# A change to a kernel

A Trainium2 kernel in raw Bass. Each change is traced through the code before it is run; then its result is given, and at the end why.

## The inputs

From the reference program:

~~~python
kernel_name = 'mk_lm_tower_d4_tok_ids256_r4_b9722d'
~~~

The reference program's inputs, by name, type and shape:

~~~text
x: int32 [4, 512]
mask_BSS_b0_1: bool [4, 512, 512]
fside_BSS_rel_dist: float32 [4, 512, 512]
L0_tok_atom_embed: float32 [100, 64]
L0_tok_neighbor_embed: float32 [100, 64]
L0_tok_w_rd: float32 [64]
L0_tok_w1: float32 [128, 64]
L0_tok_b1: float32 [64]
L0_tok_gamma: float32 [64]
L0_tok_beta: float32 [64]
L0_tok_w2: float32 [64, 64]
L0_tok_b2: float32 [64]
L0_attn_Wks: float32 [8, 64, 32]
L0_attn_Wqs: float32 [8, 64, 32]
L0_attn_Wvs: float32 [8, 64, 64]
L0_attn_Wo: float32 [8, 64, 64]
L0_ffn_gate_w: float32 [64, 16]
L0_ffn_gate_b: float32 [16]
L0_ffn_w1: float32 [16, 64, 128]
L0_ffn_b1: float32 [16, 128]
L0_ffn_w2: float32 [16, 128, 64]
L0_ffn_b2: float32 [16, 64]
L0_ffn_gamma: float32 [64]
L0_ffn_beta: float32 [64]
L1_attn_Wq: float32 [64, 64]
L1_attn_Wk: float32 [64, 64]
L1_attn_Wv: float32 [64, 64]
L1_ffn_W_gat: float32 [64, 16]
L1_ffn_att_src: float32 [4, 4]
L1_ffn_att_dst: float32 [4, 4]
L1_ffn_b_gat: float32 [16]
L1_ffn_ln_gamma: float32 [16]
L1_ffn_ln_beta: float32 [16]
L1_ffn_W1: float32 [4, 64, 128]
L1_ffn_b1: float32 [4, 128]
L1_ffn_W2: float32 [4, 128, 64]
L1_ffn_b2: float32 [4, 64]
L1_ffn_edge_index: int32 [2, 262144]
L2_attn_W_qkv: float32 [192, 64]
L2_attn_b_qkv: float32 [192]
L2_attn_kln_w: float32 [16, 1, 4]
L2_attn_kln_b: float32 [16, 1, 4]
L2_attn_vln_w: float32 [16, 1, 4]
L2_attn_vln_b: float32 [16, 1, 4]
L2_attn_W_proj: float32 [64, 64]
L2_attn_b_proj: float32 [64]
L2_ffn_router_w: float32 [8, 64]
L2_ffn_w1: float32 [8, 64, 64]
L2_ffn_b1: float32 [8, 64]
L2_ffn_w2: float32 [8, 64, 64]
L2_ffn_b2: float32 [8, 64]
L3_attn_Q: float32 [8, 32, 64]
L3_attn_K: float32 [8, 32, 64]
L3_attn_VO: float32 [8, 64, 64]
L3_ffn_ln1_w: float32 [64]
L3_ffn_ln2_w: float32 [64]
L3_ffn_wq: float32 [64, 64]
L3_ffn_wk: float32 [32, 64]
L3_ffn_wv: float32 [32, 64]
L3_ffn_wo: float32 [64, 64]
L3_ffn_router_w: float32 [8, 64]
L3_ffn_w1: float32 [8, 170, 64]
L3_ffn_w2: float32 [8, 64, 170]
L3_ffn_w3: float32 [8, 170, 64]
~~~

## The kernel

This version passes the check below. Parts that the changes do not touch are left out, as marked.

~~~python
from contextlib import ExitStack, contextmanager
import numpy as np
import concourse.bass as bass
from concourse import mybir
F32 = mybir.dt.float32
BF16 = mybir.dt.bfloat16
I32 = mybir.dt.int32
F8 = mybir.dt.float8e5
U8 = mybir.dt.uint8
U32 = mybir.dt.uint32
ALU = mybir.AluOpType
ACT = mybir.ActivationFunctionType
AX = mybir.AxisListType
P = 128
B, S, D = 4, 512, 64
NT = B * S // P
# ... lines 17 to 19 left out
LN_EPS = 1e-5
# ... lines 21 to 23 left out
class Signal:
    def __init__(self, ctx, nc, name):
        self.sem = ctx.enter_context(nc.semaphore(name))
        self.count = 0
# ... lines 28 to 30 left out
    def up(self):
        self.k += 1
        return self.s.sem
    def at(self, k):
        return self.i * self.per + (self.start + k) if self.per else self.start + k
def bc(ap, axis, n):
    shape = list(ap.shape)
    shape.insert(axis, n)
    return ap.unsqueeze(axis).to_broadcast(shape)
# ... lines 40 to 42 left out
    at = {}
    a = 0
    for n, w in CONSTS.items():
        at[n] = out[:, a:a + w]
# ... lines 47 to 76 left out
def _program(nc, T, out, ctx):
# ... lines 78 to 81 left out
    vector_done = Signal(ctx, nc, "vector_done")
# ... lines 83 to 85 left out
    PS = ctx.enter_context(nc.psum_tensor("PS", [P, 8, 512], F32))
    PSh = PS[:].rearrange("p b n -> p (b n)").bitcast(BF16).rearrange("p (b n) -> p b n", b=8)
    @contextmanager
    def stage(pe=0, act=0, dve=0, pool=0, trips=1):
# ... lines 90 to 97 left out
            def tallies(i=0):
                return [tally(s, n, i) for s, n in marks]
# ... lines 100 to 106 left out
    X = sb("X", [P, NT, D])
# ... lines 108 to 111 left out
    st = sb("st", [P, 4, NT])
    Cc = sb("Cc", [P, sum(CONSTS.values())])
    C, a = {}, 0
    for n, w in CONSTS.items():
        C[n] = Cc[:, a:a + w]
        a += w
    W = {}
# ... lines 119 to 138 left out
        with stage(pe=NT, act=4) as (block, tallies):
            @block.tensor
            def _(eng):
                pe, _, _, _ = tallies()
                for t in range(NT):
                    cols = slice((t % 4) * P, (t % 4 + 1) * P)
                    if width == 2 * D:
                        nc.tensor.matmul(PS[0:D, t // 4, cols], src[:, t, :], ident, start=True, stop=True)
                        nc.tensor.matmul(PS[D:2 * D, t // 4, cols], src[:, t, :], ident, start=True, stop=True, skip_group_check=True).then_inc(pe.up(), 1)
                    else:
                        nc.tensor.transpose(PS[0:width, t // 4, cols], src[:, t, :], ident).then_inc(pe.up(), 1)
            @block.scalar
            def _(eng):
                pe, act, _, _ = tallies()
                for c in range(4):
                    eng.wait_ge(tensor_done.sem, pe.at(4 * c + 4))
                    nc.scalar.copy(dst[:, c * 512:(c + 1) * 512], PS[0:width, c, :]).then_inc(act.up(), 1)
    def normalised(src, dst, eps=LN_EPS, center=True, gamma=None, beta=None, turned=None, act_fn=None, eps_out=None):
        n = 5 + 3 * center + (gamma is not None) + (beta is not None)
        with stage(act=1 + (act_fn is not None), dve=n - 0) as (block, tallies):
# ... lines 159 to 161 left out
                def step(ins):
                    ins.then_inc(dve.up(), 1)
                    eng.wait_ge(vector_done.sem, dve.at(dve.k))
# ... lines 165 to 182 left out
            def _(eng):
                _, act, dve, _ = tallies()
                eng.wait_ge(vector_done.sem, dve.at(3 + 3 * center))
                nc.scalar.activation(st[:, 3, :], st[:, 2, :], ACT.Sqrt).then_inc(act.up(), 1)
                if act_fn is not None:
                    eng.wait_ge(vector_done.sem, dve.at(n))
                    nc.scalar.activation(dst[:], dst[:], act_fn).then_inc(act.up(), 1)
        if turned is not None:
            transposed(dst, turned, turned.shape[0])
    def projected(srcs, width, dst, bias=None, add=None):
        per_bank = 8
        nb = NT // per_bank
        with stage(pe=NT, dve=nb) as (block, tallies):
            @block.tensor
            def _(eng):
                pe, _, _, _ = tallies()
                for t in range(NT):
                    o = PS[:, t // per_bank, (t % per_bank) * width:(t % per_bank + 1) * width]
                    for j, (s, w) in enumerate(srcs):
                        ins = nc.tensor.matmul(o, s[:, t * P:(t + 1) * P], w(t) if callable(w) else w, start=(j == 0), stop=(j == len(srcs) - 1))
                    ins.then_inc(pe.up(), 1)
# ... lines 204 to 217 left out
        with stage(dve=1) as (block, tallies):
            @block.vector
            def _(eng):
                _, _, dve, _ = tallies()
                nc.vector.tensor_tensor(dst[:], x[:], y[:], ALU.add).then_inc(dve.up(), 1)
    arena = sb("arena", [P, 16384])
    def part(at, shape, dt=F32, rows=P):
# ... lines 225 to 267 left out
    def softmax_attention(nh, G, batch, project, vo_src, vo_of, values, dst, scale, ones=1.0, causal=False, rope=None):
# ... lines 269 to 296 left out
        at = lambda signal, k: base[signal] + k + 1
# ... lines 298 to 464 left out
                v.tensor_scalar(VO[:, :, D:D + 1].rearrange("p a b -> p (a b)"), C["last"].to_broadcast([P, 4]), ones, None, ALU.mult).then_inc(vo_ready.sem, 1)
# ... lines 466 to 596 left out
        at = lambda signal, k: base[signal] + k + 1
# ... lines 598 to 612 left out
            def _(eng):
                for n in LATE:
                    eng.dma_start(W[n][:], held(n)).then_inc(late_in.sem, 16)
# ... lines 616 to 729 left out
                v.tensor_copy(VO[:, :, D:D + 1].rearrange("p a b -> p (a b)"), C["last"].to_broadcast([P, 4])).then_inc(vo_ready.sem, 1)
# ... lines 731 to 768 left out
            def _(eng):
                for n in range(2 * G):
                    eng.wait_ge(heads_normed.sem, at(heads_normed, n))
                    for j in range(2):
                        b = batch(n // 2, j)
                        if 2 * n + j >= 1:
                            eng.wait_ge(heads_added.sem, at(heads_added, 2 * n + j - 1))
                        y = dst[:, b * TB:(b + 1) * TB, :]
                        nc.gpsimd.tensor_tensor(y, y, ON[:, n % 2, j, :].rearrange("p (c d) -> p c d", d=D), ALU.add).then_inc(heads_added.sem, 1)
                eng.wait_ge(heads_added.sem, at(heads_added, 4 * G - 1))
# ... lines 779 to 783 left out
        with stage(pe=1, act=1) as (block, tallies):
            @block.tensor
            def _(eng):
                pe, _, _, _ = tallies()
                for n, (l, r) in enumerate(pairs):
                    ins = nc.tensor.matmul(PS[0:D, 0, n * D:(n + 1) * D], l, r, start=True, stop=True)
                ins.then_inc(pe.up(), 1)
            @block.scalar
            def _(eng):
                pe, act, _, _ = tallies()
                eng.wait_ge(tensor_done.sem, pe.at(1))
                nc.scalar.copy(dst[:, 0:len(pairs) * D], PS[0:D, 0, 0:len(pairs) * D]).then_inc(act.up(), 1)
# ... lines 796 to 798 left out
    L16 = sb("L16", [P, NT, 16])
# ... lines 800 to 820 left out
    def experts(E, T, rows, w1, w2, act_fn, gate, base, dst, b1=None, w3=None, b2=None, store=False, aside=None):
# ... lines 822 to 833 left out
        with nc.Block() as block:
            if aside is not None:
                @block.gpsimd
                def _(eng):
                    aside(eng)
            if store:
                @block.sync
                def _(eng):
                    for b in range(B):
                        eng.wait_ge(out_added.sem, a0 + b + 1)
                        eng.dma_start(out[b].rearrange("(t p) d -> p t d", p=P), dst[:, b * TB:(b + 1) * TB, :]).then_inc(written.sem, 16)
                    eng.wait_ge(written.sem, 16 * B)
# ... lines 846 to 895 left out
            def _(eng):
                for n in range(U + LAG):
                    if n < U:
# ... lines 899 to 905 left out
                        bias = b1(i) if b1 else 0.0
# ... lines 907 to 942 left out
        def step(ins):
            ins.then_inc(folded.sem, 1)
            done[0] += 1
# ... lines 946 to 960 left out
        for level, x, by in ((0, fine_counts, 1024.0), (1, whole_counts, 0.25)):
# ... lines 962 to 965 left out
    def features(w, srcs_T, dst, scale=None, bias=None):
        rows = dst.shape[0]
        with stage(pe=4, act=4) as (block, tallies):
            @block.tensor
            def _(eng):
                pe, _, _, _ = tallies()
                for c in range(4):
                    terms = w(c) if callable(w) else [(w, srcs_T[:, c * S:(c + 1) * S])]
                    for j, (l, r) in enumerate(terms):
                        ins = nc.tensor.matmul(PS[0:rows, c, :], l, r, start=(j == 0), stop=(j == len(terms) - 1))
                    ins.then_inc(pe.up(), 1)
            @block.scalar
            def _(eng):
                pe, act, _, _ = tallies()
                for c in range(4):
                    eng.wait_ge(tensor_done.sem, pe.at(c + 1))
                    nc.scalar.activation(dst[:, c * S:(c + 1) * S], PS[0:rows, c, :], ACT.Identity,
                                         bias=0.0 if bias is None else bias, scale=1.0 if scale is None else scale).then_inc(act.up(), 1)
# ... lines 984 to 991 left out
    R = sb("R", [P, NT, D])
# ... lines 993 to 996 left out
    row = lambda n: W["r_" + n][:]
# ... lines 998 to 1023 left out
    hits = sb("hits", [P, NT])
# ... lines 1025 to 1067 left out
    def opening():
        with nc.Block() as block:
            @block.sync
            def _(eng):
                eng.dma_start(edge_src, T["edges"][0]).then_inc(edges_in.sem, 16)
                eng.dma_start(edge_dst, T["edges"][1]).then_inc(edges_in.sem, 16)
                eng.dma_start(Cc[:], T["consts"]).then_inc(first_in.sem, 16)
                eng.wait_ge(edges_in.sem, 32)
                eng.dma_start(ADJ4, T["adj"]).then_inc(mask_in.sem, 16)
                for b in range(B):
                    eng.dma_start(by_batch(REL, b), by_batch(T["rel"], b)).then_inc(rel_in[b].sem, 16)
                for n in REST:
                    eng.dma_start(W[n][:], held(n)).then_inc(rest_in.sem, 16)
                eng.wait_ge(rest_in.sem, 16 * len(REST))
# ... lines 1082 to 1087 left out
                v.tensor_copy(pickh[:], C["pick"]).then_inc(made.sem, 1)
# ... lines 1089 to 1105 left out
            def _(eng):
# ... lines 1107 to 1133 left out
                def joined(c):
                    tiles = slice(c * 8, (c + 1) * 8)
                    eng.wait_ge(joint_done.sem, c + 1)
                    v.tensor_tensor(Y[:, tiles, :], PS[:, 4 + c, :].rearrange("p (t n) -> p t n", n=D), bc(row("tok_b1"), 1, 8), ALU.add).then_inc(joint_out.sem, 1)
                def tokens(c):
                    tiles = slice(c * 8, (c + 1) * 8)
                    eng.wait_ge(token_done.sem, c + 1)
                    v.tensor_tensor(H[:, tiles, :], PS[:, 4 + c, :].rearrange("p (t n) -> p t n", n=D), bc(row("tok_b2"), 1, 8), ALU.add).then_inc(token_out.sem, 1)
# ... lines 1142 to 1147 left out
                v.tensor_scalar(OH[:], ids[:], C["col"][0:ATOMS], None, ALU.is_equal).then_inc(ids_hot.sem, 1)
# ... lines 1149 to 1170 left out
                v.reduce_sum(st[:, 0, :], Y[:], axis=AX.X).then_inc(spread_out.sem, 1)
                eng.wait_ge(spread_out.sem, 1)
                v.tensor_scalar(st[:, 1, :], st[:, 0, :], 1.0 / D, None, ALU.mult).then_inc(spread_out.sem, 1)
                spell_out(7)
                eng.wait_ge(spread_out.sem, 2)
                v.tensor_tensor(tA[:], Y[:], bc(st[:, 1, :], 2, D), ALU.subtract).then_inc(spread_out.sem, 1)
# ... lines 1177 to 1180 left out
                v.reduce_sum(st[:, 2, :], tB[:], axis=AX.X).then_inc(spread_out.sem, 1)
                eng.wait_ge(spread_out.sem, 5)
                v.tensor_scalar(st[:, 2, :], st[:, 2, :], 1.0 / D, LN_EPS, ALU.mult, ALU.add).then_inc(spread_out.sem, 1)
                spell_out(9)
                eng.wait_ge(rooted.sem, 1)
                v.reciprocal(st[:, 3, :], st[:, 3, :]).then_inc(spread_out.sem, 1)
                eng.wait_ge(spread_out.sem, 7)
                v.tensor_tensor(X[:], tA[:], bc(st[:, 3, :], 2, D), ALU.mult).then_inc(spread_out.sem, 1)
                eng.wait_ge(spread_out.sem, 8)
                v.tensor_tensor(X[:], X[:], bc(row("tok_gamma"), 1, NT), ALU.mult).then_inc(spread_out.sem, 1)
                eng.wait_ge(spread_out.sem, 9)
                v.tensor_tensor(X[:], X[:], bc(row("tok_beta"), 1, NT), ALU.add).then_inc(spread_out.sem, 1)
# ... lines 1193 to 1276 left out
            def _(eng):
# ... lines 1278 to 1287 left out
                def bins_out(m):
                    eng.wait_ge(binned.sem, 2 * m + 2)
                    for e in range(4):
                        own = slice(32 * e, 32 * e + 32)
                        nc.scalar.copy(counted_sets[own, 4 * m:4 * m + 4], PS[own, 6 + m % 2, :].rearrange("p (g n) -> p g n", n=P)[:, :, own]).then_inc(binned_out.sem, 1)
                for b in range(B):
                    eng.wait_ge(near_summed.sem, b + 1)
                    nc.scalar.activation(NF[:, b * S:(b + 1) * S], PS[0:D, b, :], ACT.Identity, bias=0.0, scale=w("w_rd")).then_inc(near_copied.sem, 1)
# ... lines 1296 to 1299 left out
                nc.scalar.activation(st[:, 3, :], st[:, 2, :], ACT.Sqrt).then_inc(rooted.sem, 1)
# ... lines 1301 to 1319 left out
    table_set = Signal(ctx, nc, "table_set")
    idle = sb("idle", [P, 2])
# ... lines 1322 to 1330 left out
        def __init__(self, src, dst, eps=LN_EPS, center=True, gamma=None, beta=None, plus=None):
# ... lines 1332 to 1334 left out
    def entry(norms=(), turned=None, proj=(), gates=None, products=None, scales=(), late=False, aside=None):
# ... lines 1336 to 1350 left out
        with nc.Block() as block:
            if aside is not None:
                @block.gpsimd
                def _(eng):
                    aside(eng)
            if late:
                @block.sync
                def _(eng):
                    eng.wait_ge(late_in.sem, 16 * len(LATE))
            @block.vector
            def _(eng):
                v = nc.vector
                def norm(m, i, q):
                    own, tq = norm_steps[q], quarter(q)
# ... lines 1365 to 1367 left out
                    if i or base > nv[q]:
                        eng.wait_ge(own.sem, base + i)
                    k = i if m.center else i + 2
                    if k == 0:
                        v.reduce_sum(st[:, 0, tq], x, axis=AX.X).then_inc(own.sem, 1)
                    elif k == 1:
                        v.scalar_tensor_tensor(out=tA[:, tq], in0=bc(st[:, 0, tq], 2, D), scalar=-1.0 / D, in1=x, op0=ALU.mult, op1=ALU.add).then_inc(own.sem, 1)
                    elif k == 2:
                        eng.wait_ge(norm_roots[q].sem, root + 1)
                        v.reduce_sum(st[:, 2, tq], tB[:, tq], axis=AX.X).then_inc(own.sem, 1)
                    elif k == 3:
                        eng.wait_ge(norm_roots[q].sem, root + 2)
                        v.reciprocal(st[:, 3, tq], st[:, 3, tq]).then_inc(own.sem, 1)
                    elif k == 4:
                        v.tensor_tensor(m.dst[:, tq], tA[:, tq] if m.center else x, bc(st[:, 3, tq], 2, D), ALU.mult).then_inc(own.sem, 1)
                    elif k == 5 and m.gamma is not None:
                        v.tensor_tensor(m.dst[:, tq], m.dst[:, tq], bc(m.gamma, 1, TB), ALU.mult).then_inc(own.sem, 1)
                    elif k == 6 and m.beta is not None:
                        v.tensor_tensor(m.dst[:, tq], m.dst[:, tq], bc(m.beta, 1, TB), ALU.add).then_inc(own.sem, 1)
                    else:
                        s, l, r = m.plus
                        v.tensor_tensor(s[:, tq], l[:, tq], r[:, tq], ALU.add).then_inc(own.sem, 1)
                def projection(h):
                    eng.wait_ge(quarter_projected.sem, q0 + (2 * h + 2 if single else 4))
                    for j, (_, width, dst, bias) in enumerate(proj):
# ... lines 1393 to 1397 left out
                        else:
                            v.tensor_tensor(d, p, bc(bc(bias, 1, 2), 1, 4), ALU.add).then_inc(projection_out.sem, 1)
                for w_, by in scales:
                    v.tensor_scalar(w_, w_, by, None, ALU.mult).then_inc(weights_scaled.sem, 1)
# ... lines 1402 to 1415 left out
                E, eps = gates
# ... lines 1417 to 1419 left out
                count = list(gv)
# ... lines 1421 to 1499 left out
            def _(eng):
                if norms:
                    nc.scalar.activation(idle[:, 0:1], C["eps"][:, 0:1], ACT.Sqrt).then_inc(table_set.sem, 1)
# ... lines 1503 to 1505 left out
                for k in range(NS + 3):
                    for q in reversed(range(4)):
# ... lines 1508 to 1516 left out
                        if i == energy + 1:
                            eng.wait_ge(norm_steps[q].sem, nv[q] + first[n] + i)
                            nc.scalar.activation(st[:, 3, tq], st[:, 2, tq], ACT.Sqrt, bias=C["eps"][:, 0:1] if m.eps == LN_EPS else C["eps"][:, 1:2], scale=1.0 / D).then_inc(norm_roots[q].sem, 1)
                if gates is not None:
                    nc.scalar.activation(idle[:, 1:2], C["eps"][:, 0:1], ACT.Exp).then_inc(table_set.sem, 1)
# ... lines 1522 to 1527 left out
                for h in range(2):
                    a = slice(8 * h, 8 * h + 8)
                    eng.wait_ge(gate_steps[h].sem, when[h]["apart"])
                    nc.scalar.activation(g2[:, 1, a], g2[:, 0, a], ACT.Exp).then_inc(gate_exps[h].sem, 1)
                    if gates[1] is not None:
                        eng.wait_ge(gate_steps[h].sem, when[h]["rest"])
                        nc.scalar.activation(tB[:, a, 0:gates[0]], tB[:, a, 0:gates[0]], ACT.Exp).then_inc(gate_exps[h].sem, 1)
# ... lines 1535 to 1538 left out
            def _(eng):
# ... lines 1540 to 1578 left out
                for h in range(2):
                    eng.wait_ge(gate_steps[h].sem, gate_steps[h].count)
# ... lines 1581 to 1609 left out
    C4 = 4
    HV, SV = 16, 20
# ... lines 1612 to 1615 left out
    OHd = part(512, [4, C4, P])
    OHsT = part(2560, [2, C4, P // 2]).bitcast(BF16)
    OHdT = part(3072, [2, C4, P // 2]).bitcast(BF16)
    spread = part(3584, [2, C4, 16, SV])
    assert 3584 + 2 * C4 * 16 * SV <= 6144 and 6144 + 2 * COLS <= 12800 and 12800 + COLS <= 15360
    tBf = tB[:].rearrange("p a b -> p (a b)")
    sm = [tBf[:, 256 + 16 * k:272 + 16 * k].rearrange("p (c h) -> p c h", c=C4) for k in range(6)]
    hatt = tBf[:, 384:448].rearrange("p (c v) -> p c v", c=C4)
    masks = sb("masks", [P, 4, C4, 2, 16], BF16)
    masksT = sb("masksT", [P, 2, P], BF16)
    away = sb("away", [P, 16 * (HV + 4)], BF16)
    vals = sb("vals", [P, 2, C4, SV])
    tabS = sb("tabS", [P, 3, HV, NT], BF16)
    tabD = sb("tabD", [P, 3, 4, NT], BF16)
    hn = sb("hn", [P, NT, 16])
    anode = sb("anode", [P, 2, NT, 4])
    peakT = sb("peakT", [8, 16])
    peakB = sb("peakB", [P, 8])
    trips = sb("trips", [P, 1], I32)
    agg = sb("agg", [P, NT, SV])
    sg = sb("sg", [P, 4, NT, 4])
    sl = sb("sl", [P, 2, NT, 4])
    ones8 = sb("ones8", [8, P])
    lone = sb("lone", [P, HV])
    lone_att = sb("lone_att", [P, 4])
    best = sb("best", [P, 8])
    spare = sb("spare", [P, 8])
    whole = sb("whole", [P, 4 * C4], I32)
    parts_i = sb("parts_i", [P, 4, 4 * C4], I32)
    split = Signal(ctx, nc, "keys_split")
    g_tensor = Signal(ctx, nc, "graph_tensor_done")
    g_scalar = Signal(ctx, nc, "graph_scalar_done")
    g_vector = Signal(ctx, nc, "graph_vector_done")
    g_pool = Signal(ctx, nc, "graph_pool_done")
    def leaky(v, out, x):
        return v.scalar_tensor_tensor(out=out, in0=x, scalar=0.2, in1=x, op0=ALU.mult, op1=ALU.max)
    def vector_steps(steps, waits={}):
        with stage(dve=len(steps)) as (block, tallies):
            @block.vector
            def _(eng):
                _, _, dve, _ = tallies()
                for f in steps:
# ... lines 1658 to 1663 stand in the diff
        steps = []
        for k, name in ((0, "g_att_src"), (1, "g_att_dst")):
            steps.append(lambda v, name=name: v.tensor_tensor(R[:, :, 0:16], hn[:], bc(row(name), 1, NT), ALU.mult))
            steps.append(lambda v, k=k: v.reduce_sum(anode[:, k], h4(), axis=AX.X))
        for tab, src, n in ((tabS, hn[:], HV), (tabD, anode[:, 1], 4)):
            src, rest = src.rearrange("p t v -> p v t"), R[:, :, 0:n].rearrange("p t v -> p v t")
            steps.append(lambda v, tab=tab, src=src: v.tensor_copy(tab[:, 0], src))
            steps.append(lambda v, tab=tab, src=src, rest=rest: v.tensor_tensor(rest, src, tab[:, 0], ALU.subtract))
            steps.append(lambda v, tab=tab, rest=rest: v.tensor_copy(tab[:, 1], rest))
            steps.append(lambda v, tab=tab, rest=rest: v.tensor_tensor(rest, rest, tab[:, 1], ALU.subtract))
            steps.append(lambda v, tab=tab, rest=rest: v.tensor_copy(tab[:, 2], rest))
        vector_steps(steps)
    def graph_lone():
        with stage(pe=2, dve=3) as (block, tallies):
            @block.tensor
            def _(eng):
                pe, _, _, _ = tallies()
                for k in range(3):
                    ins = nc.tensor.matmul(PS[:, 1, 0:HV], identh[:, P - 1:P].to_broadcast([P, P]), tabS[:, k, :, NT - 1], start=(k == 0), stop=(k == 2))
                ins.then_inc(pe.up(), 1)
                for b in range(2):
                    ins = nc.tensor.matmul(PS[b * D:(b + 1) * D, 2, 0:NT], bins[:], C["bins"][:, b * NT:(b + 1) * NT], start=True, stop=True, skip_group_check=bool(b))
                ins.then_inc(pe.up(), 1)
            @block.vector
            def _(eng):
                pe, _, dve, _ = tallies()
                eng.wait_ge(tensor_done.sem, pe.at(1))
                nc.vector.tensor_copy(lone[:], PS[:, 1, 0:HV]).then_inc(dve.up(), 1)
                eng.wait_ge(vector_done.sem, dve.at(1))
                nc.vector.tensor_tensor(hatt[:, 0], lone[:], row("g_att_src"), ALU.mult).then_inc(dve.up(), 1)
                eng.wait_ge(tensor_done.sem, pe.at(2))
                nc.vector.tensor_copy(hits[:], PS[:, 2, 0:NT]).then_inc(dve.up(), 1)
        vector_steps([lambda v: v.reduce_sum(lone_att[:], hatt[:, 0].rearrange("p (h e) -> p h e", e=4), axis=AX.X)])
    def counted(eng, n, trips, span, f, base=0):
        a, b, c = trips
        with eng.Fori(0, c) as i:
            with eng.If(i * (a * b * span) + base < n):
                with eng.Fori(0, b) as j:
                    with eng.If(i * (a * b * span) + j * (a * span) + base < n):
                        with eng.Fori(0, a) as k:
                            with eng.If(i * (a * b * span) + j * (a * span) + k * span + base < n):
                                f(i * (a * b) + j * a + k)
    def graph_lists():
        per = 4
        with nc.Block() as block:
            @block.vector
            def _(eng):
                v = nc.vector
                n = eng.value_load(trips[0:1, 0:1], min_val=0, max_val=EPP)
                def f(r):
# ... lines 1714 to 1717 left out
                    v.tensor_copy(spare[:], best[:]).then_inc(drawn.sem, 1)
                    v.match_replace(key, best[:], key, GONE).then_inc(drawn.sem, 1)
                    w(3)
                    v.tensor_copy(drawn_keys[:, at], spare[:]).then_inc(drawn.sem, 1)
                counted(eng, n, (8, 8, 4), 8, f, 8 * AHEAD)
    def graph_peaks():
        vector_steps([lambda v: v.reduce_max(peak[:, 0:4], anode[:, 0].rearrange("p t h -> p h t"), axis=AX.X),
                      lambda v: v.memset(ones8[:], 1.0)])
        with stage(pe=2, dve=4) as (block, tallies):
            @block.tensor
            def _(eng):
                pe, _, dve, _ = tallies()
                nc.tensor.transpose(PS[0:6, 0, 0:P], peak[:, 0:6], ident).then_inc(pe.up(), 1)
                eng.wait_ge(vector_done.sem, dve.at(2))
                nc.tensor.matmul(PS[:, 1, 0:6], ones8[0:6, :], peakT[0:6, 8:14], start=True, stop=True).then_inc(pe.up(), 1)
            @block.vector
            def _(eng):
                pe, _, dve, _ = tallies()
                eng.wait_ge(tensor_done.sem, pe.at(1))
                nc.vector.reduce_max(peakT[0:6, 0:1], PS[0:6, 0, 0:P], axis=AX.X).then_inc(dve.up(), 1)
                eng.wait_ge(vector_done.sem, dve.at(1))
                nc.vector.tensor_scalar(peakT[0:6, 8:14], ident[0:6, 0:6], peakT[0:6, 0:1], None, ALU.mult).then_inc(dve.up(), 1)
                eng.wait_ge(tensor_done.sem, pe.at(2))
                nc.vector.tensor_copy(peakB[:, 0:6], PS[:, 1, 0:6]).then_inc(dve.up(), 1)
                eng.wait_ge(vector_done.sem, dve.at(3))
                nc.vector.tensor_tensor(trips[:], peakB[:, 4:5], peakB[:, 5:6], ALU.max).then_inc(dve.up(), 1)
    VS, PS_, AS, LS = 13, 3, 4, 1
    def one_hots(v, t, par2, par4):
        at = bass.ds(t * C4, C4) if not isinstance(t, int) else slice(t * C4, (t + 1) * C4)
# ... lines 1747 to 1755 left out
        at = bass.ds(i * 16, 16) if not isinstance(i, int) else slice(i * 16, i * 16 + 16)
# ... lines 1757 to 1765 left out
    def graph_zeros(eng):
# ... lines 1767 to 1769 left out
        for a, n, k in ((0, HV, 0), (16 * HV, 4, 1)):
            v.tensor_scalar(away[:, a:a + 16 * n].rearrange("p (v h) -> p v h", h=16), bc(C["own"][:, 16 * k:16 * k + 16], 1, n), NEG, None, ALU.mult).then_inc(zeros_made.sem, 1)
        eng.wait_ge(zeros_made.sem, 6)
    def graph_start():
        with nc.Block() as block:
            @block.tensor
            def _(eng):
                eng.matmul(PS[:, 4, 0:16 * SV], OHd[:, 1, 0, :], spread[:, 0, 0].rearrange("p h v -> p (h v)"),
                           start=True, stop=True, skip_group_check=True).then_inc(g_tensor.sem, LAG * PS_)
            @block.vector
            def _(eng):
                split_keys(eng, nc.vector, 0, 0)
                for k, hot_ in enumerate(one_hots(nc.vector, 0, 0, 0)):
                    hot_().then_inc(first_hots.sem, 1)
                eng.wait_ge(first_hots.sem, 4)
                eng.memset(sm[0], 0.0).then_inc(g_vector.sem, LAG * VS)
            @block.scalar
            def _(eng):
                eng.activation(PS[:, 0:4, 0:16 * (HV + 4)], vals[:, 0, 0, 0:1].unsqueeze(1).to_broadcast([P, 4, 16 * (HV + 4)]), ACT.Copy).then_inc(g_scalar.sem, LAG * AS)
            @block.gpsimd
            def _(eng):
                eng.memset(sm[1], 0.0).then_inc(g_pool.sem, LAG * LS)
    def graph_sums():
        def at(i, s, back, k, per):
# ... lines 1794 to 1800 stand in the diff
                def f(i):
                    for s in range(4):
                        V = lambda back, k: at(i, s, back, k, VS)
                        A = lambda back, k: at(i, s, back, k, AS)
                        eng.wait_ge(g_scalar.sem, A(1, 3))
                        eng.wait_ge(g_vector.sem, V(1, 13))
                        for c in range(C4):
                            nc.tensor.transpose(PSh[:, 5, c * P:(c + 1) * P], OHs[:, s % 2, c], identh[:])
                        nc.tensor.transpose(PSh[:, 5, C4 * P:(C4 + 1) * P], masks[:, s].rearrange("p c k h -> p (c k h)"), identh[:])
                        for c in range(C4):
                            ins = nc.tensor.transpose(PS[:, 6, c * P:(c + 1) * P], OHd[:, s, c], ident)
                        ins.then_inc(g_tensor.sem, 1)
                        eng.wait_ge(g_pool.sem, at(i, s, 1, 1, LS))
                        for c in range(C4):
                            ins = nc.tensor.matmul(PS[:, 4, 0:16 * SV], OHd[:, (s - 3) % 4, c], spread[:, (s - 3) % 2, c].rearrange("p h v -> p (h v)"),
                                                   start=False, stop=False, skip_group_check=True)
# ... lines 1817 to 1830 left out
            def _(eng):
                def f(i):
                    for s in range(4):
                        eng.wait_ge(g_tensor.sem, at(i, s, 0, 1, PS_))
                        nc.scalar.copy(masksT[:, s % 2], PSh[:, 5, C4 * P:(C4 + 1) * P]).then_inc(g_scalar.sem, 1)
                        nc.scalar.copy(OHsT[:, s % 2], PSh[:, 5, 0:C4 * P].rearrange("p (c n) -> p c n", n=P)).then_inc(g_scalar.sem, 1)
                        nc.scalar.copy(OHdT[:, s % 2], PS[:, 6, :].rearrange("p (c n) -> p c n", n=P)).then_inc(g_scalar.sem, 1)
                        eng.wait_ge(g_vector.sem, at(i, s, 0, 9, VS))
                        nc.scalar.activation(vals[:, (s - 1) % 2, :, HV:SV], sm[5], ACT.Exp).then_inc(g_scalar.sem, 1)
                trip(eng, f)
            @block.sync
            def _(eng):
                for n in LAST:
                    eng.dma_start(W[n][:], held(n)).then_inc(last_in.sem, 16)
                eng.wait_ge(last_in.sem, 16 * len(LAST))
            @block.gpsimd
            def _(eng):
                def f(i):
                    for s in range(4):
                        eng.wait_ge(g_vector.sem, at(i, s, 0, 1, VS))
                        eng.wait_ge(g_tensor.sem, at(i, s, 1, 2, PS_))
                        m = masks[:, (s - 2) % 4, :, 1].unsqueeze(3).to_broadcast([P, C4, 16, SV])
                        x = vals[:, (s - 2) % 2].unsqueeze(2).to_broadcast([P, C4, 16, SV])
                        nc.gpsimd.tensor_tensor(spread[:, (s - 2) % 2], m, x, ALU.mult).then_inc(g_pool.sem, 1)
                trip(eng, f)
            @block.vector
            def _(eng):
                v = nc.vector
                def f(i):
                    for s in range(4):
                        k = [0]
                        def own():
                            eng.wait_ge(g_vector.sem, at(i, s, 0, k[0], VS))
                        def step(ins):
                            ins.then_inc(g_vector.sem, 1)
                            k[0] += 1
# ... lines 1867 to 1870 left out
                        feats = x[:, :, 0:HV].rearrange("p c (h e) -> p c h e", e=4)
# ... lines 1872 to 1874 left out
                        x = vals[:, (s - 1) % 2]
                        step(v.reduce_max(x, PS[:, 0:C4, 0:16 * (HV + 4)].rearrange("p c (v h) -> p c v h", h=16), axis=AX.X))
                        own()
                        step(v.tensor_tensor(hatt, x[:, :, 0:HV], bc(row("g_att_src"), 1, C4), ALU.mult))
                        step(v.tensor_tensor(sm[2], x[:, :, HV:SV], bc(peakB[:, 0:4], 1, C4), ALU.add))
                        own()
                        step(v.reduce_sum(sm[1], hatt.rearrange("p c (h e) -> p c h e", e=4), axis=AX.X))
                        step(leaky(v, sm[4], sm[2]))
                        own()
                        step(v.tensor_tensor(sm[1], sm[1], x[:, :, HV:SV], ALU.add))
                        own()
                        step(leaky(v, sm[3], sm[1]))
                        own()
                        step(v.tensor_tensor(sm[5], sm[3], sm[4], ALU.subtract))
                        if s == 2:
                            split_keys(eng, v, i + 1, i * 9 + 9)
                        eng.wait_ge(g_tensor.sem, at(i, s, 0, 2, PS_))
                        for hot_ in one_hots(v, i * 4 + (s + 1), (s + 1) % 2, (s + 1) % 4):
# ... lines 1893 to 1898 stand in the diff
        graph_peaks()
        graph_lone()
# ... lines 1901 to 1970 stand in the diff
    def channel_norm(Z, gamma, beta, eps=1e-5):
        z = Z[:].rearrange("p t (h d) -> p (t h) d", d=4)
        a4 = tA[:].rearrange("p t (h d) -> p (t h) d", d=4)
        b4 = tB[:].rearrange("p t (h d) -> p (t h) d", d=4)
        with stage(act=1, dve=11) as (block, tallies):
            @block.vector
            def _(eng):
                _, act, dve, _ = tallies()
                v = nc.vector
                def step(ins):
                    ins.then_inc(dve.up(), 1)
                    eng.wait_ge(vector_done.sem, dve.at(dve.k))
                step(v.reduce_sum(chan[:, 0, :], z, axis=AX.X))
                step(v.tensor_scalar(chan[:, 0, :], chan[:, 0, :], 0.25, None, ALU.mult))
                step(v.tensor_tensor(a4, z, bc(chan[:, 0, :], 2, 4), ALU.subtract))
                step(v.tensor_tensor(b4, a4, a4, ALU.mult))
                step(v.reduce_sum(chan[:, 1, :], b4, axis=AX.X))
# ... lines 1988 to 1995 left out
            def _(eng):
                _, act, dve, _ = tallies()
                eng.wait_ge(vector_done.sem, dve.at(6))
                nc.scalar.activation(chan[:, 2, :], chan[:, 1, :], ACT.Sqrt).then_inc(act.up(), 1)
    chan = sb("chan", [P, 3, NT * 16])
    def l2_attn():
# ... lines 2002 to 2004 left out
        with stage(pe=1, dve=1) as (block, tallies):
            @block.tensor
            def _(eng):
                pe, _, _, _ = tallies()
                for b in range(B):
                    for t in range(TB):
                        ins = nc.tensor.matmul(PS[0:D, 0, b * D:(b + 1) * D], Y[:, b * TB + t, :], R[:, b * TB + t, :], start=(t == 0), stop=(t == TB - 1))
                ins.then_inc(pe.up(), 1)
            @block.vector
            def _(eng):
                pe, _, dve, _ = tallies()
                eng.wait_ge(tensor_done.sem, pe.at(1))
                nc.vector.tensor_tensor(KVm[:], PS[0:D, 0, 0:B * D].rearrange("p (b n) -> p b n", n=D), bc(C["heads"][0:D], 1, B), ALU.mult).then_inc(dve.up(), 1)
# ... lines 2018 to 2021 left out
        with stage(act=1, dve=2) as (block, tallies):
            @block.scalar
            def _(eng):
                _, act, _, _ = tallies()
                nc.scalar.activation(Y[:], Y[:], ACT.Gelu).then_inc(act.up(), 1)
            @block.vector
            def _(eng):
                _, act, dve, _ = tallies()
                nc.vector.tensor_tensor(H[:], H[:], X[:], ALU.add).then_inc(dve.up(), 1)
                eng.wait_ge(scalar_done.sem, act.at(1))
                eng.wait_ge(vector_done.sem, dve.at(1))
                nc.vector.tensor_tensor(H[:], H[:], Y[:], ALU.add).then_inc(dve.up(), 1)
# ... lines 2034 to 2064 left out
def laid_out(i):
# ... lines 2066 to 2077 left out
    W = {}
    R = {}
# ... lines 2080 to 2142 left out
~~~

## The check

Each version is built for the chip and then run in the instruction-level simulator with its race detector on. The run must end, and the outputs must be finite and agree with the reference within bounds. A version can fail by a data race, a semaphore race, a deadlock, NaN or inf, wrong values, a read of memory that it has not written, or a refusal by the build. The simulator fills memory that was never written with NaN and refuses most reads of bytes that still belong to an earlier tile.

## Change 1, to the kernel above

~~~diff
--- before.py
+++ after.py
@@ -1658,6 +1658,13 @@
                     f(nc.vector).then_inc(dve.up(), 1)
                     eng.wait_ge(vector_done.sem, dve.at(dve.k))
     zeros_made = Signal(ctx, nc, "zeros_made")
+    last_picks = Signal(ctx, nc, "last_picks")
+    last_exps = Signal(ctx, nc, "last_exps")
+    last_spread = Signal(ctx, nc, "last_spread")
+    last_sums = Signal(ctx, nc, "last_sums")
+    share_steps = Signal(ctx, nc, "share_steps")
+    feature_steps = Signal(ctx, nc, "feature_steps")
+    feature_root = Signal(ctx, nc, "feature_root")
     first_hots = Signal(ctx, nc, "first_one_hots")
     def graph_nodes():
         h4 = lambda: R[:, :, 0:16].rearrange("p t (h e) -> p t h e", e=4)
@@ -1794,7 +1801,7 @@
             return i * (4 * per) + ((s - back + LAG) * per + k)
         def trip(eng, f):
             n = eng.value_load(trips[0:1, 0:1], min_val=0, max_val=EPP)
-            counted(eng, n + 15, (4, 5, 7), 4 * C4, f)
+            counted(eng, n, (4, 5, 7), 4 * C4, f)
         with nc.Block() as block:
             @block.tensor
             def _(eng):
@@ -1893,6 +1900,126 @@
                             step(hot_())
                         assert k[0] == VS
                 trip(eng, f)
+    def graph_end():
+        att4 = lambda n: n[:].rearrange("p c (h e) -> p c h e", e=4)
+        own, alone = R[:, :, 0:16], R[:, :, 16:32]
+        heads = lambda x: x.rearrange("p t (h e) -> p t h e", e=4)
+        up4 = lambda x: x.unsqueeze(3).to_broadcast([P, NT, 4, 4])
+        feats = agg[:, :, 0:HV]
+        extra, mean_beta = sg[:, 2], spare[:, 0:4]
+        s0, s1 = st[:, 0, :], st[:, 1, :]
+        last = lambda n: PS[:, 4, 0:16 * SV].rearrange("p (t v) -> p t v", v=SV)[:, :, n]
+        with nc.Block() as block:
+            @block.tensor
+            def _(eng):
+                def add(t, par):
+                    for c in range(C4):
+                        ins = nc.tensor.matmul(PS[:, 4, 0:16 * SV], OHd[:, t, c], spread[:, par, c].rearrange("p h v -> p (h v)"), start=False, stop=False, skip_group_check=True)
+                    ins.then_inc(last_sums.sem, 1)
+                add(1, 1)
+                eng.wait_ge(last_spread.sem, 1)
+                add(2, 0)
+                eng.wait_ge(last_spread.sem, 2)
+                add(3, 1)
+            @block.gpsimd
+            def _(eng):
+                eng.wait_ge(last_picks.sem, 1)
+                nc.gpsimd.tensor_tensor(spread[:, 0], masks[:, 2, :, 1].unsqueeze(3).to_broadcast([P, C4, 16, SV]), vals[:, 0].unsqueeze(2).to_broadcast([P, C4, 16, SV]), ALU.mult).then_inc(last_spread.sem, 1)
+            @block.scalar
+            def _(eng):
+                eng.wait_ge(share_steps.sem, 8)
+                nc.scalar.activation(sg[:, 1], sg[:, 0], ACT.Exp).then_inc(last_exps.sem, 1)
+                nc.scalar.activation(sl[:, 1], sl[:, 0], ACT.Exp).then_inc(last_exps.sem, 1)
+                eng.wait_ge(last_picks.sem, 9)
+                nc.scalar.activation(vals[:, 1, :, HV:SV], sm[5], ACT.Exp).then_inc(last_exps.sem, 1)
+                nc.scalar.activation(idle[:, 0:1], C["eps"][:, 0:1], ACT.Sqrt).then_inc(table_set.sem, 1)
+                eng.wait_ge(feature_steps.sem, 9)
+                nc.scalar.activation(st[:, 2, :], s1, ACT.Sqrt, bias=C["eps"][:, 0:1], scale=1.0 / 16).then_inc(feature_root.sem, 1)
+            @block.vector
+            def _(eng):
+                v = nc.vector
+                n_pick, n_share, n_feat = [0], [0], [0]
+                def pick(ins):
+                    ins.then_inc(last_picks.sem, 1)
+                    n_pick[0] += 1
+                def picked_():
+                    eng.wait_ge(last_picks.sem, n_pick[0])
+                def share(ins):
+                    ins.then_inc(share_steps.sem, 1)
+                    n_share[0] += 1
+                def shared():
+                    eng.wait_ge(share_steps.sem, n_share[0])
+                def feat(ins):
+                    ins.then_inc(feature_steps.sem, 1)
+                    n_feat[0] += 1
+                    eng.wait_ge(feature_steps.sem, n_feat[0])
+                y, x = vals[:, 0], vals[:, 1]
+                weighted = lambda z: (z[:, :, 0:HV].rearrange("p c (h e) -> p c h e", e=4), z[:, :, HV:SV].unsqueeze(3).to_broadcast([P, C4, 4, 4]))
+                f, by = weighted(y)
+                pick(v.tensor_tensor(f, f, by, ALU.mult))
+                pick(v.reduce_max(x, PS[:, 0:C4, 0:16 * (HV + 4)].rearrange("p c (v h) -> p c v h", h=16), axis=AX.X))
+                d = x[:, :, HV:SV]
+                share(v.tensor_tensor(sg[:, 0], anode[:, 0], anode[:, 1], ALU.add))
+                share(v.tensor_tensor(sg[:, 1], anode[:, 1], bc(peakB[:, 0:4], 1, NT), ALU.add))
+                share(v.tensor_tensor(sl[:, 0], anode[:, 1], bc(lone_att[:], 1, NT), ALU.add))
+                picked_()
+                pick(v.tensor_tensor(hatt, x[:, :, 0:HV], bc(row("g_att_src"), 1, C4), ALU.mult))
+                pick(v.tensor_tensor(sm[2], d, bc(peakB[:, 0:4], 1, C4), ALU.add))
+                shared()
+                share(leaky(v, sg[:, 2], sg[:, 0]))
+                share(leaky(v, sg[:, 3], sg[:, 1]))
+                share(leaky(v, sl[:, 1], sl[:, 0]))
+                picked_()
+                pick(v.reduce_sum(sm[1], hatt.rearrange("p c (h e) -> p c h e", e=4), axis=AX.X))
+                pick(leaky(v, sm[4], sm[2]))
+                shared()
+                share(v.tensor_tensor(sg[:, 0], sg[:, 2], sg[:, 3], ALU.subtract))
+                share(v.tensor_tensor(sl[:, 0], sl[:, 1], sg[:, 3], ALU.subtract))
+                picked_()
+                pick(v.tensor_tensor(sm[1], sm[1], d, ALU.add))
+                picked_()
+                pick(leaky(v, sm[3], sm[1]))
+                picked_()
+                pick(v.tensor_tensor(sm[5], sm[3], sm[4], ALU.subtract))
+                assert (n_pick[0], n_share[0]) == (9, 8)
+                eng.wait_ge(last_exps.sem, 2)
+                share(v.tensor_tensor(heads(own), heads(hn[:]), up4(sg[:, 1]), ALU.mult))
+                share(v.tensor_tensor(sl[:, 1], sl[:, 1], bc(hits[:], 2, 4), ALU.mult))
+                eng.wait_ge(last_exps.sem, 3)
+                f, by = weighted(x)
+                pick(v.tensor_tensor(f, f, by, ALU.mult))
+                picked_()
+                eng.wait_ge(last_sums.sem, 1)
+                v.tensor_tensor(spread[:, 1], masks[:, 3, :, 1].unsqueeze(3).to_broadcast([P, C4, 16, SV]), x.unsqueeze(2).to_broadcast([P, C4, 16, SV]), ALU.mult).then_inc(last_spread.sem, 1)
+                shared()
+                share(v.tensor_tensor(heads(alone), heads(bc(lone[:], 1, NT)), up4(sl[:, 1]), ALU.mult))
+                share(v.tensor_tensor(extra, sl[:, 1], sg[:, 1], ALU.add))
+                share(v.reduce_sum(mean_beta, row("g_ln_beta").rearrange("p (h e) -> p e h", e=4), axis=AX.X))
+                shared()
+                share(v.tensor_tensor(own, own, alone, ALU.add))
+                share(v.scalar_tensor_tensor(out=extra, in0=sg[:, 1], scalar=1e-16, in1=extra, op0=ALU.mult, op1=ALU.add))
+                share(v.tensor_scalar(mean_beta, mean_beta, 0.25, None, ALU.mult))
+                shared()
+                eng.wait_ge(last_sums.sem, 3)
+                v.tensor_tensor(feats, last(slice(0, HV)), own, ALU.add).then_inc(feature_steps.sem, 1)
+                v.tensor_tensor(extra, last(slice(HV, SV)), extra, ALU.add).then_inc(feature_steps.sem, 1)
+                n_feat[0] = 2
+                eng.wait_ge(feature_steps.sem, 2)
+                feat(v.reciprocal(sg[:, 3], extra))
+                feat(v.tensor_tensor(heads(feats), heads(feats), up4(sg[:, 3]), ALU.mult))
+                feat(v.tensor_tensor(feats, feats, bc(row("g_b_gat"), 1, NT), ALU.add))
+                feat(v.reduce_sum(s0, feats, axis=AX.X))
+                feat(v.scalar_tensor_tensor(out=feats, in0=bc(s0, 2, 16), scalar=-1.0 / 16, in1=feats, op0=ALU.mult, op1=ALU.add))
+                feat(v.tensor_tensor(own, feats, feats, ALU.mult))
+                feat(v.reduce_sum(s1, own, axis=AX.X))
+                assert n_feat[0] == 9
+                feat(v.tensor_tensor(feats, feats, bc(row("g_ln_gamma"), 1, NT), ALU.mult))
+                eng.wait_ge(feature_root.sem, 1)
+                feat(v.reciprocal(st[:, 3, :], st[:, 2, :]))
+                feat(v.tensor_tensor(feats, feats, bc(st[:, 3, :], 2, 16), ALU.mult))
+                feat(v.reduce_sum(sg[:, 0], feats.rearrange("p t (h e) -> p t e h", e=4), axis=AX.X))
+                feat(v.scalar_tensor_tensor(out=L16[:, :, 0:4], in0=sg[:, 0], scalar=0.25, in1=bc(mean_beta, 1, NT), op0=ALU.mult, op1=ALU.add))
+        table_set.count += 1
     def l1_ffn():
         entry([Norm(H, X)], turned=XT2[:], proj=[(w("g_w"), 16, hn, None)], aside=graph_zeros)
         graph_nodes()
@@ -1901,70 +2028,7 @@
         graph_lists()
         graph_start()
         graph_sums()
-        with stage(dve=13, act=2) as (block, tallies):
-            @block.vector
-            def _(eng):
-                _, act, dve, _ = tallies()
-                v = nc.vector
-                def step(ins):
-                    ins.then_inc(dve.up(), 1)
-                    eng.wait_ge(vector_done.sem, dve.at(dve.k))
-                step(v.tensor_tensor(sg[:, 0], anode[:, 0], anode[:, 1], ALU.add))
-                step(v.tensor_tensor(sg[:, 1], anode[:, 1], bc(peakB[:, 0:4], 1, NT), ALU.add))
-                step(v.tensor_tensor(sl[:, 0], anode[:, 1], bc(lone_att[:], 1, NT), ALU.add))
-                step(leaky(v, sg[:, 2], sg[:, 0]))
-                step(leaky(v, sg[:, 3], sg[:, 1]))
-                step(leaky(v, sl[:, 1], sl[:, 0]))
-                step(v.tensor_tensor(sg[:, 0], sg[:, 2], sg[:, 3], ALU.subtract))
-                step(v.tensor_tensor(sl[:, 0], sl[:, 1], sg[:, 3], ALU.subtract))
-                step(v.tensor_copy(agg[:], PS[:, 4, 0:16 * SV].rearrange("p (t v) -> p t v", v=SV)))
-                eng.wait_ge(scalar_done.sem, act.at(2))
-                step(v.tensor_tensor(sl[:, 1], sl[:, 1], bc(hits[:], 2, 4), ALU.mult))
-                step(v.tensor_tensor(agg[:, :, HV:SV], agg[:, :, HV:SV], sl[:, 1], ALU.add))
-                step(v.tensor_tensor(R[:, :, 0:16].rearrange("p t (h e) -> p t h e", e=4), bc(lone[:], 1, NT).rearrange("p t (h e) -> p t h e", e=4),
-                                     sl[:, 1].unsqueeze(3).to_broadcast([P, NT, 4, 4]), ALU.mult))
-                step(v.tensor_tensor(agg[:, :, 0:HV], agg[:, :, 0:HV], R[:, :, 0:16], ALU.add))
-            @block.scalar
-            def _(eng):
-                _, act, dve, _ = tallies()
-                eng.wait_ge(vector_done.sem, dve.at(7))
-                nc.scalar.activation(sg[:, 1], sg[:, 0], ACT.Exp).then_inc(act.up(), 1)
-                eng.wait_ge(vector_done.sem, dve.at(8))
-                nc.scalar.activation(sl[:, 1], sl[:, 0], ACT.Exp).then_inc(act.up(), 1)
-        own = R[:, :, 0:16]
-        own4 = own.rearrange("p t (h e) -> p t h e", e=4)
-        feats = agg[:, :, 0:HV]
-        feats4 = feats.rearrange("p t (h e) -> p t h e", e=4)
-        up4 = lambda x: x.unsqueeze(3).to_broadcast([P, NT, 4, 4])
-        s0, s1 = st[:, 0, :], st[:, 1, :]
-        vector_steps([
-            lambda v: v.tensor_tensor(own4, hn[:].rearrange("p t (h e) -> p t h e", e=4), up4(sg[:, 1]), ALU.mult),
-            lambda v: v.tensor_tensor(feats, feats, own, ALU.add),
-            lambda v: v.tensor_tensor(sg[:, 2], agg[:, :, HV:SV], sg[:, 1], ALU.add),
-            lambda v: v.scalar_tensor_tensor(out=sg[:, 2], in0=sg[:, 1], scalar=1e-16, in1=sg[:, 2], op0=ALU.mult, op1=ALU.add),
-            lambda v: v.reciprocal(sg[:, 3], sg[:, 2]),
-            lambda v: v.tensor_tensor(feats4, feats4, up4(sg[:, 3]), ALU.mult),
-            lambda v: v.tensor_tensor(feats, feats, bc(row("g_b_gat"), 1, NT), ALU.add),
-            lambda v: v.reduce_sum(s0, feats, axis=AX.X),
-            lambda v: v.tensor_scalar(s0, s0, 1.0 / 16, None, ALU.mult),
-            lambda v: v.tensor_tensor(feats, feats, bc(s0, 2, 16), ALU.subtract),
-            lambda v: v.tensor_tensor(own, feats, feats, ALU.mult),
-            lambda v: v.reduce_sum(s1, own, axis=AX.X),
-            lambda v: v.tensor_scalar(s1, s1, 1.0 / 16, LN_EPS, ALU.mult, ALU.add),
-        ])
-        with stage(act=1) as (block, tallies):
-            @block.scalar
-            def _(eng):
-                _, act, _, _ = tallies()
-                nc.scalar.activation(st[:, 2, :], s1, ACT.Sqrt).then_inc(act.up(), 1)
-        vector_steps([
-            lambda v: v.reciprocal(st[:, 3, :], st[:, 2, :]),
-            lambda v: v.tensor_tensor(feats, feats, bc(st[:, 3, :], 2, 16), ALU.mult),
-            lambda v: v.tensor_tensor(feats, feats, bc(row("g_ln_gamma"), 1, NT), ALU.mult),
-            lambda v: v.tensor_tensor(feats, feats, bc(row("g_ln_beta"), 1, NT), ALU.add),
-            lambda v: v.reduce_sum(sg[:, 0], feats.rearrange("p t (h e) -> p t e h", e=4), axis=AX.X),
-            lambda v: v.tensor_scalar(L16[:, :, 0:4], sg[:, 0], 0.25, None, ALU.mult),
-        ])
+        graph_end()
         entry(gates=(4, None))
         experts(4, 4, P, lambda e: w("f1_w1")[:, e // 2 * P:(e // 2 + 1) * P], lambda e: w("f1_w2")[:, e * D:(e + 1) * D],
                 ACT.Gelu, one_gate, H, H, b1=lambda e: w("f1_b1")[:, e:e + 1], b2=b2h[:, 1])
~~~

### Trace

1. The hunks in order.
 - Seven new semaphores: `last_picks`, `last_exps`, `last_spread`, `last_sums`, `share_steps`, `feature_steps`, `feature_root`.
 - `trip` in `graph_sums` now counts `n` instead of `n + 15`, so the loop loses its drain trip.
 - New `graph_end`: one block with TensorE, GpSimd, ScalarE and VectorE streams. It touches `OHd`, `spread`, `masks`, `vals`, `sm`, `hatt`, `sg`, `sl`, `R`, `st`, `agg`, `spare`, `L16`, PSUM banks 0-3 and 4, and `idle`. It also adds one to `table_set.count`.
 - `l1_ffn` drops its stage and vector steps and calls `graph_end()`.

2. Trip count. The span is 4*C4 = 16 keys, four steps of four.
 - In step s the printed lines sum group s-3 (`OHd[:, (s - 3) % 4, c]`), spread group s-2, and reduce group s-1.
 - Old count for n = 17: 32/16 = 2 trips, groups 0..7, sums through group 4, just enough.
 - New count for n = 17: `i * 16 < 17` gives 2 trips, with sums through group 4 and groups 5, 6, 7 left for `graph_end`.
 - For n = 1 there is one trip: group 0 is summed in it and the others are left over.
 - No key group is lost as long as the tail does three groups. The case n = 0 would need data with no live keys, and the inputs do not suggest that.

3. Does the tail find the right slots? After s = 3, group 1 (mod 4) is in `spread[:, (3-2)%2]` = slot 1, which matches `add(1, 1)`.
 - Group 2 has its values in `vals[:, (3-1)%2]` = slot 0 and its mask in `masks[:, 2]`, which matches the GpSimd line and `add(2, 0)`.
 - Group 3 uses `vals[:, 1]`, `masks[:, 3]` and `add(3, 1)`.
 - The one-hots made at s = 3 go to slot 4 % 4 = 0, so `OHd` 1, 2 and 3 survive. The slots agree.
 - The gather matmuls that fill banks 0-3 are in omitted lines. The loop reads group s-1 there at step s, so the tail's `reduce_max` for group 3 fits that lag.

4. VectorE `pick` chain.
 - pick 1 multiplies `vals[:, 0]` in place; pick 2 writes x; a wait at 2 follows.
 - picks 3 and 4 write `hatt` and `sm[2]`, wait 4; picks 5 and 6 write `sm[1]` and `sm[4]`, wait 6; pick 7, wait 7; pick 8, wait 8; pick 9 writes `sm[5]`.
 - ScalarE waits 9 before its Exp into `vals[:, 1, :, HV:SV]`, and the last reader of those bytes was pick 7.
 - VectorE waits `last_exps` at 3 before pick 10, then waits 10. Every same-engine read after a write has its semaphore wait, which the Trainium skill's VectorE page says is needed.

5. `share` chain: 3 + 3 + 2 = 8, matching the assertion and ScalarE's wait at 8.
 - The Exp into `sg[:, 1]` follows share 5, its last reader. The Exp into `sl[:, 1]` follows share 8.
 - VectorE waits `last_exps` at 2, then does shares 9 and 10, with a wait at 10 before shares 11-13. A wait at 13 comes before 14-16, and a wait at 16 before the features. Closed.

6. Features: two increments, then reciprocal 3, multiply 4, bias 5, sum 6, centring 7, square 8, sum 9.
 - ScalarE waits 9 and takes the root of s1/16 + eps, equal to the old form given the existing `C["eps"][:, 0:1]` use for `LN_EPS`.
 - Gamma is applied early and beta is replaced by its mean over heads, which is algebraically equal: 0.25*sum(feats) + 0.25*sum(beta).
 - The denominator is last + sl1 + sg1 + 1e-16*sg1, as before. The values agree.

7. PSUM. TensorE adds into bank 4 while VectorE reads banks 0-3. VectorE reads bank 4 only after `last_sums` reaches 3, which the third `add` supplies. `start=False` continues bits set by `graph_start`. No bank is shared at one time. GpSimd touches only SBUF operands.

8. `spread[:, 1]`. `add(1, 1)` reads it and increments `last_sums` to 1. VectorE waits `eng.wait_ge(last_sums.sem, 1)` before overwriting it, so this write after read is ordered.

9. `last_spread` has two writers: GpSimd's multiply into `spread[:, 0]` ends in `.then_inc(last_spread.sem, 1)`, and VectorE's multiply into `spread[:, 1]` ends in the same increment. TensorE does `eng.wait_ge(last_spread.sem, 1)` and then `add(2, 0)`, which reads `spread[:, 0]`. Can VectorE's increment be the first?
 - VectorE's waits before its multiply are `last_picks` (its own increments), `share_steps` (its own), `last_exps` 2 and 3 (ScalarE), and `last_sums` 1 (TensorE).
 - ScalarE waits only on `share_steps` and `last_picks`. TensorE's `add(1, 1)` waits for nothing in this block.
 - GpSimd's multiply starts after `last_picks` 1, and no VectorE, ScalarE or TensorE wait before the VectorE increment depends on its completion.
 - The two increments are therefore unordered. A value of 1 can come from VectorE while GpSimd is still writing `spread[:, 0]`, and TensorE's read would then be unprotected.

10. Does timing hide it? GpSimd handles 4*16*20 = 1280 two-input elements, about 2.8 µs at the 2.6 cycles per element the Trainium skill's GPSIMD page measures. VectorE meanwhile has a 1280-element PSUM reduction, more than fifteen small operations, a round trip to ScalarE and another 1280-element multiply. GpSimd normally finishes first, so the values would probably be right and the TensorE read would probably see written data. That rests on duration and not on a dependency. The wait at 2 before `add(3, 1)` needs both increments and is sound.

11. Other new semaphores: `last_picks`, `share_steps` and `feature_steps` are incremented by VectorE only, `last_exps` and `feature_root` by ScalarE only, and `last_sums` by TensorE only. All required totals are reached: picks 10, exps 3, sums 3, spread 2, root 1. TensorE's second wait needs VectorE, which of TensorE's work needs only `last_sums` 1, so there is no cycle. `table_set.count += 1` matches the single added increment.

12. Weighing. Arithmetic, slots, the drain and deadlock freedom all hold up. The one fault is the shared `last_spread`: a threshold of 1 that either of two unordered engines can meet. It exists on every schedule as an ambiguity of the wait, while an actual stale read is only possible. With the race detector on, the forecast is a report on that semaphore. The remaining doubt is whether the detector judges only the increments in the order that occurs.

Verdict before the run: it fails with a semaphore race (chance of passing: 25 in 100).

### Result

The version failed with a semaphore race.

~~~text
SemaphoreRace: DVE (I-5799) increments semaphore 206:last_spread from 1 to 2 and is not ordered after PE (I-5743)'s wait for it >= 1, which can be met by Pool (I-5755) (incremented it to 1) and also by this update: on hardware the wait may pass after either.
~~~

## Trying a fix

Step 9 found this fault: DVE (I-5799) is VectorE's `spread[:, 1]` multiply, Pool (I-5755) GpSimd's, PE (I-5743)'s wait the one before `add(2, 0)`. VectorE's increment must follow GpSimd's; one wait supplies that without another semaphore.

~~~diff
--- before.py
+++ after.py
@@ -1991,4 +1991,5 @@
                 picked_()
                 eng.wait_ge(last_sums.sem, 1)
+                eng.wait_ge(last_spread.sem, 1)
                 v.tensor_tensor(spread[:, 1], masks[:, 3, :, 1].unsqueeze(3).to_broadcast([P, C4, 16, SV]), x.unsqueeze(2).to_broadcast([P, C4, 16, SV]), ALU.mult).then_inc(last_spread.sem, 1)
                 shared()
~~~

VectorE now passes `last_spread` at 1 only after GpSimd's multiply has completed, so its own increment is ordered after the one that TensorE's first wait counts and can only make 2. GpSimd needs only `last_picks` 1, which VectorE gave long before, so no cycle arises and no total changes. The other new semaphores have one incrementing engine each. What remains is a second fault behind this one, perhaps in left-out loop lines; that risk looks small. Chance of passing: 90 in 100.

The patched version passed the check.

The run confirms that the patched version passes the whole check; it was not run on a chip. The added wait cures the fault but orders more than the data needs: VectorE's multiply into `spread[:, 1]` can no longer start before GpSimd's into `spread[:, 0]` has completed, although neither reads or writes the other's slot.

## Why change 1 failed

The rule decides the case: an increment that a wait does not count is safe when it is ordered after that wait, or after the increments that the wait counted. VectorE's increment was ordered after neither. Before the change the drain trips did this work: GpSimd made both slots of `spread`, and TensorE waited on `g_pool`, which in the printed lines GpSimd alone increments.

A chip could be harmed: engines are synchronised only through semaphores, by the Trainium skill's architecture page, so a late GpSimd would let TensorE read unfinished `spread[:, 0]`. Whether the timing ever allows it is not run.

The trace in hindsight. The forecast was right, and step 9 decided it by listing VectorE's waits one by one. One sentence of step 9 is false as written: ScalarE also waits on `feature_steps` at 9. That wait comes after its three Exp activations, so it orders nothing before VectorE's increment of `last_spread`, and the step's conclusion holds.

Step 2's trip counts stand on recount. With `n + 15` = 32, trips 0 and 1 run, and step s sums group s-3, so key groups 0 to 4 are summed, which covers 17 keys; the new count also gives 2 trips.

Step 4's `pick` chain and step 5's sums recount correctly. Step 3 rested on left-out lines for the matmuls filling banks 0-3, and said so. Step 10's timing argument is an estimate, not run. The result settles step 12's doubt: the checker flagged the race although GpSimd incremented first. That the patched version passes with one wait added agrees with step 11, which found no fault in the other new semaphores.

To carry over. When a change lets two engines increment one semaphore, check for every wait below the full total that no other engine's increment can meet it; if one can, give each producer its own semaphore, or order the other increment after the one that the wait is meant to count or after the wait itself.
